# A change to a kernel

A Trainium2 kernel in raw Bass. Each change is traced through the code before it is run; then its result is given, and at the end why.

## The inputs

From the reference program:

~~~python
kernel_name = 'mk_gnn_resnorm_d4_gnn_r8_03eb74'
~~~

The reference program's inputs, by name, type and shape:

~~~text
x: float32 [1250, 1024]
src: int32 [21250]
dst: int32 [21250]
edge_type_8: int32 [21250]
L0_gnn_W: float32 [1024, 1024]
L0_gnn_b: float32 [1024]
L1_gnn_W_self0: float32 [1024, 1024]
L1_gnn_W_neigh0: float32 [1024, 1024]
L1_gnn_b0: float32 [1024]
L1_gnn_W_self1: float32 [1024, 1024]
L1_gnn_W_neigh1: float32 [1024, 1024]
L1_gnn_b1: float32 [1024]
L2_gnn_rms_w: float32 [1024]
L2_gnn_W_down: float32 [1024, 256]
L2_gnn_Wl: float32 [256, 256]
L2_gnn_Wr: float32 [256, 256]
L2_gnn_att: float32 [4, 64]
L2_gnn_W_up: float32 [256, 1024]
L3_gnn_weight: float32 [8, 1024, 1024]
L3_gnn_root: float32 [1024, 1024]
L3_gnn_bias: float32 [1024]
L3_gnn_w_gate: float32 [2048, 1024]
L3_gnn_b_gate: float32 [1024]
~~~

## The kernel

This version passes the check below. Parts that the changes do not touch are left out, as marked.

~~~python
from contextlib import ExitStack
import concourse.bass as bass
from concourse import mybir
F32 = mybir.dt.float32
F32R = mybir.dt.float32r
F16 = mybir.dt.float16
I32 = mybir.dt.int32
ALU = mybir.AluOpType
ACT = mybir.ActivationFunctionType
AX = mybir.AxisListType
N = 1250
D = 1024
NT = 10
EP = 128
ET = 167
E_LAST = 41
NREL = 8
ROWS = [128] * 9 + [98]
HW = [640, 610]
HC = [[(0, 384), (384, 256)], [(0, 384), (384, 226)]]
CH = [(0, 418), (418, 416), (834, 416)]
TPAD = 1280
RPAD = 10240
LN_EPS = 1e-5
RMS_EPS = 1e-6
NEG = -3.0e38
XS = 1024.0
# ... lines 28 to 34 stand in the diff
YS = 56.0
BH = 2 * NBR
NW = 8 * (16 - BH) + 16
NS, NU = 11, 4
def behind(t):
    return min(max(int(t / 20), 0), 33)
SPLIT2 = [behind(33 + 17.5 * (n - 2)) for n in range(16)]
SPLIT_WA = [behind(36 + 17.5 * (n + 1)) for n in range(16)]
SPLIT_SLAB = [behind((270, 270, 270, 270, 288, 288, 288, 288, 306, 306, 306)[q] if q < NS else
                     315 + 61.4 * ((q - NS) // 8) + 30.7 + 3.84 * ((q - NS) % 8 + 1)) for q in range(16 * NBR)]
class Signal:
    counted = False
    def __init__(self, h, step=1):
        self.h, self.step, self.n, self.at, self.total = h, step, 0, {}, 0
    def tick(self, *key):
        self.n += self.step
        self.at[key] = self.n
        return self.h, self.step
    def __call__(self, *key):
        return self.h, self.at[key] if Signal.counted else self.at.get(key, 0)
    def now(self):
        return self.h, self.n
class Banks:
    def __init__(self, tiles, nothing):
        self.tiles, self.of, self.former, self.out = tiles, {}, {}, {None: (nothing, 0)}
        self.start()
    def start(self):
        self.turn, self.holds = 0, [None] * 8
    def take(self, *key, n=8, b=None):
        if b is None:
            b = self.turn % n
            self.turn += 1
        self.of[key], self.former[key], self.holds[b] = b, self.holds[b], key
        return self.tiles[b]
    def empty(self, *key):
        return self.out[self.former[key]] if Signal.counted else self.out[None]
    def at(self, *key):
        return self.tiles[self.of.get(key, 0)]
    def taken_out(self, signal, *key):
        h, step = signal.tick("bank", *key)
        self.out[key] = signal.now()
        return h, step
class Waits:
    def __init__(self, e):
        self.e, self.seen = e, {}
    def wait_ge(self, h, v):
        if v > self.seen.get(h, 0):
            self.seen[h] = v
            self.e.wait_ge(h, v)
class Rehearsal:
    def op(self, *a, **k):
        return self
    wait_ge = then_inc = dma_start = indirect_dma_start = matmul = transpose = activation = mul = memset = op
    affine_select = iota = tensor_copy = tensor_tensor = tensor_scalar = scalar_tensor_tensor = tensor_reduce = op
    reciprocal = bn_stats = bn_aggr = op
def dedupe_groups(t0, n):
    return [list(range(g, min(g + 4, t0 + n))) for g in range(t0, t0 + n, 4)]
DUP0, DUP1 = ([(ts, slice(t0, min(t0 + n, ET)) if ts[-1] == min(t0 + n, ET) - 1 else None)
               for t0 in range(0, ET, n) for ts in dedupe_groups(t0, min(n, ET - t0))] for n in (17, 34))
def program(nc, x, xt, src, dst, ety, w0, b0, ws0, wn0, bb0, ws1, wn1, bb1, rmsw, wdown, wl, wr, att, wup, wupt,
            wrel, wslab, root, bias, wgate, bgate, out):
    ctx = ExitStack()
    with ctx:
        def at(name, shape, dt, kb):
            return nc.alloc_sbuf_tensor_at(name, shape, dt, offset=BASE + int(kb * KB))
        def dram(name, shape, dt=F32):
            return nc.dram_tensor(name, shape, dt, kind="Internal").ap()
        T0 = [dram(f"T0_{i}", (TPAD, N)) for i in range(3)]
        TR = dram("TR", (RPAD, N))
        EM = dram("EM", (TPAD, N * 4))
        X1 = dram("X1", (N, D))
        X2 = dram("X2", (N, D))
        HD = dram("HD", (N, D))
        ZD = dram("ZD", (N, D))
        BD = dram("BD", (N, N))
        XW = dram("XW", (2, 8, 128, N))
        WW = dram("WW", (2, 8, 128, 2, 2, 128))
        GD = dram("GD", (128, 2, N))
        XL = dram("XL", (N, 256))
        XR = dram("XR", (N, 256))
        UD = dram("UD", (NBR, N, D))
        VD = dram("VD", (NBR, 2, 128, D))
        XD = dram("XD", (2, 128, NT, D), F16)
        signals = []
        def steps(name):
            s = Signal(ctx.enter_context(nc.semaphore(name)))
            signals.append(s)
            return s
        def landed(name):
            s = Signal(ctx.enter_context(nc.semaphore(name)), 16)
            signals.append(s)
            return s
        P, V, A, G = steps("tensor_done"), steps("vector_done"), steps("scalar_done"), steps("gpsimd_done")
        edges, t0_fill0, b_in = landed("edges"), landed("t0_fill0"), landed("b_in")
# ... lines 129 to 135 stand in the diff
        z_in, x2_out = [landed(f"z_in{i}") for i in range(NZ)], [landed(f"x2_out{i}") for i in range(NZ)]
        wd_in, xl_out, ed_out = landed("wd_in"), landed("xl_out"), landed("ed_out")
        w2_in, wut_in = [landed(f"w2_in{i}") for i in range(3)], landed("wut_in")
        xw_out, ww_out = [landed(f"xw_out{i}") for i in range(3)], [landed(f"ww_out{i}") for i in range(2)]
        slab_w, u_out = [landed(f"slab_w{i}") for i in range(6)], [landed(f"u_out{i}") for i in range(NU)]
        u_in, v_in, xd_out, xd_in = [landed(f"u_in{i}") for i in range(4)], landed("v_in"), landed("xd_out"), landed("xd_in")
        rows_in, em_put = [landed(f"rows_in{i}") for i in range(2)], landed("em_put")
        em_in, bd_in = [landed(f"em_in{i}") for i in range(2)], [landed(f"bd_in{i}") for i in range(2)]
        wu_in, x2_in, bg_in, acc_in = landed("wu_in"), landed("x2_in"), landed("bg_in"), landed("acc_in")
        ws_in, gd_out, gd_in = [landed(f"ws_in{i}") for i in range(6)], landed("gd_out"), landed("gd_in")
        tr_in, w3_in = [landed(f"tr_in{i}") for i in range(NA)], [landed(f"w3_in{i}") for i in range(3)]
        xs_in, out_put = [landed(f"xs_in{i}") for i in range(3)], [landed(f"out_put{i}") for i in range(8)]
        psum = Banks([ctx.enter_context(nc.psum_tensor(f"ps{i}", [128, 512], F32)) for i in range(8)], P.h)
# ... lines 149 to 155 stand in the diff
        adr = at("adr", [EP, 2, ET], I32, 10.375)
        ef = at("ef", [EP, 3, ET], F32, 11.75)
        key = at("key", [EP, 2, ET], F32, 13.75)
        dup = at("dup", [EP, 2, ET], F32, 15.125)
        tt = [at(f"tt{i}", [128, 256], F32, 11.75 + i) for i in range(5)]
        trash_i = at("trash_i", [128, 2], I32, 17.5)
        trash = at("trash", [128, 2], F32, 17.53125)
        onesf = at("onesf", [128, 2], F32, 17.59375)
        rw = at("rw", [128, 8], F32, 17.625)
        brel = at("brel", [128, 8], F32, 17.65625)
        bg = at("bg", [128, 8], F32, 17.6875)
        ident16 = at("ident16", [128, 128], F16, 17.71875)
        deg = at("deg", [128, 10], F32, 17.96875)
        dis = at("dis", [128, 10], F32, 18.03125)
        dinv = at("dinv", [128, 10], F32, 18.09375)
        rms = at("rms", [128, 10], F32, 18.15625)
        t10 = at("t10", [128, 10], F32, 18.21875)
        mvb = at("mvb", [128, NT, 2], F32, 18.28125)
        rsd = at("rsd", [128, NT], F32, 18.375)
        vpe = at("vpe", [128, NT], F32, 18.4375)
        nmr = at("nmr", [128, NT], F32, 18.5)
        stb = at("stb", [128, NT, 4, 6], F32, 18.5625)
        onesb = at("onesb", [128, 128], F32R, 18.5625)
        O = 19.5
        eqj = at("eqj", [EP, 8, EP], F16, O + 186.25)
        wt = at("wt", [128, 8, D], F32, O + 40)
# ... lines 182 to 188 stand in the diff
        ylo = at("ylo", [128, NT, D], F32R, O + 80)
        xT = at("xT", [128, 8, N], F32, O)
        xtl = at("xtl", [128, 8, N], F32R, O)
        xth = at("xth", [128, 8, N], F32R, O + 39.25)
        am = at("am", [128, NT, N], F32R, O + 78.5)
        zt = [at(f"zt{i}", [128, D], F32, kb) for i, kb in enumerate((3, 11.75, O + 128, O + 132))]
        hhi = at("hhi", [128, NT, 256], F32R, O + 127.5)
        hlo = at("hlo", [128, NT, 256], F32R, O + 137.5)
        wb = [at(f"wb{i}", [128, 2, 8, 256], F32R, O + 147.5 + 16 * i) for i in range(2)]
        wp = [at(f"wp{i}", [128, 8, 128], F32, O + 179.5 + 4 * i) for i in range(2)]
        lt = [at(f"lt{i}", [128, D], F32, O + 163.5 + 4 * i) for i in range(NL)]
        zl = [at(f"zl{i}", [128, D], F32, kb) for i, kb in enumerate(
            (11.75, O + 147.5, O + 151.5, O + 155.5, O + 159.5, O + 179.5, O + 183.5))]
        t3 = [at("t31", [128, 256], F32, 1), at("t32", [128, 256], F32, 2), tt[4]]
        wd = at("wd", [128, 8, 256], F32, O + 127.5)
        wlr = at("wlr", [128, 2, 2, 256], F32, O + 135.5)
        xd = at("xd", [128, 2, N], F32, O + 94.5)
        wds = at("wds", [128, 2, 8, 256], F32R, O + 78.5)
        xlx = at("xlx", [128, NT, 4, 65], F32, O + 150)
        xrn = at("xrn", [128, NT, 256], F32, O + 160.25)
        atb = at("atb", [128, 256], F32, O + 171)
        zg = at("zg", [128, NT, 256], F32, O + 104.5)
        zh = at("zh", [128, NT, 256], F32, O + 114.5)
        ed = at("ed", [128, NT, 4], F32, O + 187.5)
        wraw2 = [at(f"wraw2{i}", [128, 8, 128], F32, O + 172.25 + 4 * i) for i in range(3)]
        whl2 = [at(f"whl2{i}", [128, 2, 8, 128], F32R, O + 78.5 + 8 * i) for i in range(3)]
        wut = at("wut", [128, 8, 256], F32, O + 104.5)
        wus = at("wus", [128, 2, 8, 256], F32R, O + 112.5)
        ones = at("ones", [128, 128], F32, 0.5)
        wmean = at("wmean", [128, 256], F32, 15.75)
# ... lines 219 to 231 left out
        ee = at("ee", [EP, ET, 4], F32, O + 184.5)
# ... lines 233 to 264 left out
        on = [at(f"on{i}", [128, D], F32, O + 80 + 4 * i) for i in range(2)]
# ... lines 266 to 268 left out
        gw = [at(f"wt{i}", [128, 2, 2, 128], F32R, O + (103, 180.25)[i]) for i in range(2)]
# ... lines 270 to 279 left out
        def tensor(pe):
# ... lines 281 to 299 left out
            def project(n):
# ... lines 301 to 303 left out
                w.wait_ge(*paced[0]("w0"))
                w.wait_ge(*paced[1]("w0"))
                w.wait_ge(*psum.empty("y", n))
                sum_of(ps[0:r, :], [(xin[:, k, 128 * i:128 * i + r], wt[:, k, c]) for k in range(8)]).then_inc(*P.tick("y", n))
# ... lines 308 to 317 left out
            for k in range(NT):
# ... lines 319 to 323 left out
                w.wait_ge(*V("bp", k))
                for c, (c0, cn) in enumerate(CH):
                    i = pe.matmul(rs[c][:, 0:cn], onesb[0:r, :], bp[0:r, k, c0:c0 + cn], start=(k == 0), stop=(k == NT - 1))
# ... lines 327 to 334 left out
            for i in range(NT):
                r = ROWS[i]
                for j in range(2):
                    ps = psum.take("z", i, j)
                    w.wait_ge(*psum.empty("z", i, j))
                    for k in range(NT):
                        w.wait_ge(*V("y", k, j))
                        for q, y in enumerate((yhi, ylo)):
                            ins = pe.matmul(ps[0:r, :], bp[0:ROWS[k], k, 128 * i:128 * i + r],
# ... lines 344 to 351 left out
            for d in TURN_D:
                r = ROWS[d]
                for g in range(3):
                    ps = psum.take("am", d, g)
                    w.wait_ge(*psum.empty("am", d, g))
                    turn(ps, [(ps[0:ROWS[k], 128 * m:128 * m + r], bp[0:r, d, 128 * k:128 * k + ROWS[k]].bitcast(F32),
# ... lines 358 to 443 left out
            for g in range(BH):
                for m0 in (0, 6):
                    for m in range(m0, m0 + 6):
                        psum.take("u", g, m)
                    for k in range(8):
                        t = sl[(8 * g + k) % NS]
                        w.wait_ge(*V("slab", 8 * g + k))
                        for m in range(m0, m0 + 6):
# ... lines 452 to 465 left out
                            elif m == 11:
                                i.then_inc(*P.tick("slab", 8 * g + k))
                P.at["slab", 8 * g + 7] = P.at["u", g, 11]
# ... lines 469 to 644 left out
        def rsqrt(dve, w, y, v, t, *key):
# ... lines 646 to 652 left out
            dve.tensor_scalar(out=t, in0=t, scalar1=-0.5, scalar2=1.5, op0=ALU.mult, op1=ALU.add).then_inc(*V.tick())
            w.wait_ge(*V.now())
            dve.tensor_tensor(y, y, t, ALU.mult).then_inc(*V.tick("rsqrt", *key))
        def rstd(dve, w, stage, i0, i1):
            w.wait_ge(*V.now())
            dve.tensor_scalar(out=vpe[:, i0:i1], in0=mvb[:, i0:i1, 1], scalar1=LN_EPS, scalar2=None,
                              op0=ALU.add).then_inc(*V.tick("vpe", stage, i0))
# ... lines 660 to 666 left out
        def vector(dve):
# ... lines 668 to 678 left out
            dve.scalar_tensor_tensor(out=key[:, 0, :], in0=ef[:, 1, :], scalar=float(N), in1=ef[:, 0, :],
                                     op0=ALU.mult, op1=ALU.add).then_inc(*V.tick())
            dve.scalar_tensor_tensor(out=key[:, 1, :], in0=ef[:, 2, :], scalar=float(N), in1=ef[:, 0, :],
                                     op0=ALU.mult, op1=ALU.add).then_inc(*V.tick())
            w.wait_ge(*V.now())
            dve.scalar_tensor_tensor(out=key[:, 1, :], in0=key[:, 1, :], scalar=float(N), in1=ef[:, 1, :],
                                     op0=ALU.mult, op1=ALU.add).then_inc(*V.tick("key"))
            eq_turn = [0]
            def equal_keys(n, ts, whole):
# ... lines 688 to 690 left out
                for m, t in enumerate(ts):
# ... lines 692 to 694 left out
                    dve.tensor_scalar(out=eqj[:, j, :], in0=pv, scalar1=key[:, n, t:t + 1], scalar2=0.0, op0=ALU.is_equal,
                                      op1=ALU.add, accum_out=cnt[:, n, t:t + 1]).then_inc(*V.tick())
                    s = psum.taken_out(V, "eq", n, ts[0]) if t == ts[-1] else V.tick()
                    dve.scalar_tensor_tensor(out=eqj[:, j + 1, :], in0=pv, scalar=key[:, n, t:t + 1], in1=lmask[0:EP, 0:EP],
                                             op0=ALU.is_equal, op1=ALU.mult, accum_out=dup[:, n, t:t + 1]).then_inc(*s)
                if whole is None:
                    return
                s = whole
                w.wait_ge(*V.now())
                dve.tensor_scalar(out=dup[:, n, s], in0=dup[:, n, s], scalar1=1.0, scalar2=None, op0=ALU.min).then_inc(*V.tick())
                dve.tensor_scalar(out=ef[:, n, s], in0=key[:, n, s], scalar1=trash[0:EP, n:n + 1], scalar2=-1.0,
                                  op0=ALU.subtract, op1=ALU.mult).then_inc(*V.tick())
                w.wait_ge(*V.now())
                dve.tensor_tensor(ef[:, n, s], ef[:, n, s], dup[:, n, s], ALU.mult).then_inc(*V.tick())
                w.wait_ge(*V.now())
                dve.tensor_tensor(adr[:, n, s], ef[:, n, s], key[:, n, s], ALU.add).then_inc(*V.tick("adr", n, ts[-1]))
            def project(n):
                i, j = n // 2, n % 2
                r, c = ROWS[i], slice(512 * j, 512 * j + 512)
                w.wait_ge(*P("y", n))
                w.wait_ge(*b_in("b0"))
                dve.tensor_tensor(yraw[0:r, i, c], psum.at("y", n)[0:r, :], bc[0:r, c], ALU.add).then_inc(
                    *psum.taken_out(V, "y", n))
            for ts, whole in DUP0:
                equal_keys(0, ts, whole)
            dve.memset(mvb[:, :, :], 1.0).then_inc(*V.tick())
            more = iter(DUP1)
            for n in range(16):
                project(n)
                for ts, whole in [g for _, g in zip(range(3), more)]:
                    equal_keys(1, ts, whole)
            for ts, whole in more:
                equal_keys(1, ts, whole)
            dve.tensor_copy(onesb[:, :], onesf[:, 0:1].broadcast_to([128, 128])).then_inc(*V.tick("onesb"))
# ... lines 729 to 745 stand in the diff
                if k == 0:
                    for n in range(16, 20):
                        project(n)
            w.wait_ge(*V.now())
            dve.memset(dgp[:, :, :], 0.0).then_inc(*V.tick())
            w.wait_ge(*P("rowsum"))
            for i in range(NT):
                m = 0
                for c, (c0, cn) in enumerate(CH):
                    lo, hi = max(128 * i, c0), min(128 * i + ROWS[i], c0 + cn)
                    if lo < hi:
                        w.wait_ge(*V.now())
                        dve.scalar_tensor_tensor(
                            out=dgj[:, m, 0:hi - lo], in0=psum.at("rowsum", c)[:, lo - c0:hi - c0], scalar=1.0,
                            in1=ident[:, lo - 128 * i:hi - 128 * i], op0=ALU.mult, op1=ALU.mult,
                            accum_out=dgp[:, m, i:i + 1]).then_inc(*V.tick())
                        m += 1
            for c in range(3):
                psum.out["rowsum", c] = V.now()
            w.wait_ge(*V.now())
            dve.tensor_tensor(dgp[:, 0, :], dgp[:, 0, :], dgp[:, 1, :], ALU.add).then_inc(*V.tick())
            w.wait_ge(*V.now())
            dve.tensor_copy(deg[:, 0:9], dgp[:, 0, 0:9]).then_inc(*V.tick())
            dve.tensor_copy(deg[0:98, 9:10], dgp[0:98, 0, 9:10]).then_inc(*V.tick("deg"))
            rsqrt(dve, w, dis[:, :], deg[:, :], t10[:, :], "dis")
            w.wait_ge(*V("rsqrt", "dis"))
            for j in range(2):
                c = slice(512 * j, 512 * j + 512)
                for i in range(NT):
                    r = ROWS[i]
# ... lines 776 to 779 left out
            w.wait_ge(*V("bp", 9))
            dve.tensor_scalar(out=dinv[:, 0:9], in0=dinv[:, 0:9], scalar1=1.0, scalar2=None, op0=ALU.max).then_inc(*V.tick())
            dve.tensor_scalar(out=dinv[0:98, 9:10], in0=dinv[0:98, 9:10], scalar1=1.0, scalar2=None,
                              op0=ALU.max).then_inc(*V.tick())
            w.wait_ge(*V.now())
            dve.reciprocal(dinv[:, 0:9], dinv[:, 0:9]).then_inc(*V.tick())
            dve.reciprocal(dinv[0:98, 9:10], dinv[0:98, 9:10]).then_inc(*V.tick("dinv"))
# ... lines 787 to 795 left out
            for i in range(NT):
                r, a = ROWS[i], i % NX
                w.wait_ge(*x_in[a](i))
                for j in range(2):
                    c = slice(512 * j, 512 * j + 512)
                    w.wait_ge(*P("z", i, j))
                    dve.scalar_tensor_tensor(out=zt[a][0:r, c], in0=psum.at("z", i, j)[0:r, :], scalar=dis[0:r, i:i + 1],
                                             in1=zt[a][0:r, c], op0=ALU.mult, op1=ALU.add).then_inc(
# ... lines 804 to 844 left out
            def finish_inner(q, i):
# ... lines 846 to 851 left out
                dve.tensor_tensor(tt[a][0:r, :], ps[0:r, 0:256], bc[0:r, cq], ALU.add).then_inc(*V.tick())
                w.wait_ge(*V.now())
                dve.scalar_tensor_tensor(out=tt[a][0:r, :], in0=ps[0:r, 256:512], scalar=dinv[0:r, i:i + 1], in1=tt[a][0:r, :],
                                         op0=ALU.mult, op1=ALU.add).then_inc(*psum.taken_out(V, "so", 0, q, i))
# ... lines 856 to 861 left out
            def finish_outer(q, i):
# ... lines 863 to 867 left out
                dve.tensor_tensor(o, o, bc[0:r, cq], ALU.add).then_inc(*V.tick())
                w.wait_ge(*P("so", 1, q, i))
                w.wait_ge(*V.now())
                dve.tensor_tensor(o, o, ps[0:r, 0:256], ALU.add).then_inc(*V.tick())
                w.wait_ge(*V.now())
                dve.scalar_tensor_tensor(out=o, in0=ps[0:r, 256:512], scalar=dinv[0:r, i:i + 1], in1=o, op0=ALU.mult,
                                         op1=ALU.add).then_inc(*psum.taken_out(V, "so", 1, q, i))
# ... lines 875 to 881 left out
            w.wait_ge(*V("dinv"))
            for s in x1_out:
                w.wait_ge(*s("last"))
            w.wait_ge(*bd_out("bd"))
# ... lines 886 to 930 left out
            dve.tensor_scalar(out=vpe[:, :], in0=t10[:, :], scalar1=RMS_EPS, scalar2=None, op0=ALU.add).then_inc(*V.tick("rmsv"))
# ... lines 932 to 934 left out
            for s in x2_out:
                w.wait_ge(*s("last"))
# ... lines 937 to 947 left out
            for i in range(NT):
                r = ROWS[i]
                w.wait_ge(*V.now())
                dve.tensor_tensor(zg[0:r, i, :].rearrange("p (h d) -> p h d", h=4), xlx[0:r, i, :, 0:64],
                                  xrn[0:r, i, :].rearrange("p (h d) -> p h d", h=4), ALU.add).then_inc(*V.tick())
# ... lines 953 to 958 left out
                dve.tensor_reduce(out=ed[0:r, i, :], in_=zg[0:r, i, :].rearrange("p (h d) -> p h d", h=4), axis=AX.X,
                                  op=ALU.add).then_inc(*V.tick("ed", i))
            dve.memset(ones[:, :], 1.0).then_inc(*V.tick("ones"))
            for s in (*t_out, *t_in):
                w.wait_ge(*s("last"))
# ... lines 964 to 981 left out
            def low_slab(q):
                t = sl[q % NS]
                w.wait_ge(*A("slab", q))
                dve.tensor_tensor(t[:, 1, :], sw[q % 6][:, :], t[:, 0, :].bitcast(F32), ALU.subtract).then_inc(*V.tick("slab", q))
# ... lines 986 to 989 left out
            for b, t0 in enumerate(range(0, ET, NB)):
                a, m = b % 2, min(NB, ET - t0)
                zl_, zr_, to = gl[a][:, 0:m, :], gr[a][:, 0:m, :], ee[:, t0:t0 + m, :].rearrange("p m h -> p (m h)")
                w.wait_ge(*rows_in[a](b))
                dve.tensor_tensor(zl_, zl_, zr_, ALU.add).then_inc(*V.tick())
# ... lines 995 to 1001 left out
                dve.tensor_reduce(out=to, in_=zl_.rearrange("p m (h d) -> p (m h) d", h=4), axis=AX.X,
                                  op=ALU.add).then_inc(*V.tick("ee", b))
# ... lines 1004 to 1027 left out
            def normalise(i):
# ... lines 1029 to 1031 left out
                dve.tensor_scalar(out=rd[0:r, a, :], in0=pv[:, :, 64], scalar1=1e-16, scalar2=None, op0=ALU.add).then_inc(*V.tick())
# ... lines 1033 to 1040 left out
            for s in (xl_out, ed_out, *xw_out, *ww_out):
                w.wait_ge(*s("last"))
# ... lines 1043 to 1066 left out
            for s in em_in:
                w.wait_ge(*s("last"))
# ... lines 1069 to 1076 left out
            for i in range(NT):
                r = ROWS[i]
                for j in range(2):
                    c = slice(512 * j, 512 * j + 512)
                    w.wait_ge(*P("z3", i, j))
                    dve.tensor_tensor(z3[i][0:r, c], psum.at("z3", i, j)[0:r, :], z3[i][0:r, c], ALU.add).then_inc(
# ... lines 1083 to 1100 left out
            for h in range(2):
                if h == 0:
                    rest_x3(range(5))
                for o in range(8):
                    n = 8 * h + o
                    for o0, cn in HC[h]:
# ... lines 1107 to 1111 left out
                        dve.tensor_tensor(av, psum.at("root", n, o0)[:, 0:cn], av, ALU.add).then_inc(*t)
# ... lines 1113 to 1137 left out
            def build(r):
# ... lines 1139 to 1145 left out
                for i in range(NT):
                    w.wait_ge(*u_in[2 * (r % 2) + i // 5](r))
                    for j in range(2):
# ... lines 1149 to 1154 left out
                        dve.tensor_tensor(ty[a][0:rk, :], psum.at("y3", r, i, j)[0:rk, :], uu[r % 2][0:rk, i, j, :],
                                          ALU.add).then_inc(*t)
# ... lines 1157 to 1168 left out
            def add_to_acc(n, rel, h, o):
                for c, (o0, cn) in enumerate(HC[h]):
# ... lines 1171 to 1178 left out
                    if rel == 0:
                        w.wait_ge(*bg_in("bg"))
                        w.wait_ge(*G("root", 8 * h + o))
                        dve.scalar_tensor_tensor(out=av, in0=tmp[q][:, 0:cn], scalar=brel[:, o:o + 1], in1=av, op0=ALU.add,
                                                 op1=ALU.add).then_inc(*V.tick())
                    else:
                        dve.tensor_tensor(av, tmp[q][:, 0:cn], av, ALU.add).then_inc(*V.tick())
# ... lines 1186 to 1217 left out
            def statistics(i):
                for j in range(2):
                    to = on[i % 2] if i < 5 else on_end[i - 5]
                    w.wait_ge(*A("out", i, j))
                    dve.bn_stats(stb[0:ROWS[i], i, j, :], to[0:ROWS[i], 512 * j:512 * j + 512]).then_inc(*V.tick())
                aggregate(i, 2)
            def put_out(i0, i1):
                rstd(dve, w, "rs4", i0, i1)
                for i in range(i0, i1):
                    if i % 2 == 0:
                        r, to = ROWS[i], on[i % 2] if i < 5 else on_end[i - 5]
                        w.wait_ge(*V.now())
                        dve.tensor_scalar(out=to[0:r, :], in0=to[0:r, :], scalar1=mvb[0:r, i, 0:1], scalar2=rsd[0:r, i:i + 1],
                                          op0=ALU.subtract, op1=ALU.mult).then_inc(*V.tick("out", i))
            for h in range(2):
# ... lines 1233 to 1239 left out
                for o in range(8):
                    s = 8 * (16 + h - BH) + o
                    xa = xs[(8 * h + o) % 3]
                    for c, (o0, cn) in enumerate(HC[h]):
# ... lines 1244 to 1251 left out
                        dve.scalar_tensor_tensor(out=zz[q][:, 0:cn], in0=psum.at("zg", h, o, c)[:, 0:cn], scalar=bg[:, o:o + 1],
                                                 in1=xa[:, o0:o0 + cn], op0=ALU.add, op1=ALU.add).then_inc(*t)
                        w.wait_ge(*A("tanh", h, o, c))
                        w.wait_ge(*P("x3", h, o, c))
                        dve.scalar_tensor_tensor(out=tmp[q][:, 0:cn], in0=px[:, 0:cn], scalar=-1.0 / XS, in1=tmp[q][:, 0:cn],
                                                 op0=ALU.mult, op1=ALU.add).then_inc(*V.tick())
# ... lines 1258 to 1262 left out
                        dve.scalar_tensor_tensor(out=av, in0=px[:, 0:cn], scalar=2.0 / XS, in1=zz[q][:, 0:cn], op0=ALU.mult,
                                                 op1=ALU.add).then_inc(*t)
# ... lines 1265 to 1273 left out
        def scalar(act):
# ... lines 1275 to 1309 left out
            for s in x1_out:
                s.at["last",] = s.n
# ... lines 1312 to 1325 left out
            def high_weights(layer, n, q):
                for m in range(2):
                    a = w_turn[0] % 2
                    w.wait_ge(*w_in[a](w_turn[0]))
                    if m == 0:
                        if layer == 0 and q == 0:
                            w.wait_ge(*P("am", 5 if n == 0 else 7, 2))
                            w.wait_ge(*bd_out("bd"))
# ... lines 1334 to 1377 left out
            for s in x1_out:
                w.wait_ge(*s("last"))
# ... lines 1380 to 1406 left out
            for s in t_out:
                s.at["last",] = s.n
# ... lines 1409 to 1422 left out
            for s in x2_out:
                s.at["last",] = s.n
            root_of(rms[:, :], vpe[:, :], V("rmsv"), "rms")
            for i in range(NT):
# ... lines 1427 to 1430 left out
                act.dma_start(XR[128 * i:128 * i + r, :], xrn[0:r, i, :]).then_inc(*xl_out.tick("last"))
            w.wait_ge(*em_fill("em"))
            for i in range(NT):
                r, a0 = ROWS[i], 128 * i * (N + 1)
                w.wait_ge(*V("ed", i))
                act.dma_start(diag[a0:a0 + (r - 1) * (N + 1) + 1:N + 1, :], ed[0:r, i, :]).then_inc(*ed_out.tick("last"))
# ... lines 1437 to 1443 left out
            for s in t_out:
                w.wait_ge(*s("last"))
            def high_slab(q):
                if q < 2:
                    w.wait_ge(*V("wus"))
                elif q < 4:
                    w.wait_ge(*xl_out("last"))
# ... lines 1451 to 1453 left out
                elif q == NS - 1:
                    for s in ww_out:
                        w.wait_ge(*s("last"))
                else:
                    w.wait_ge(*P("slab", q - NS))
                w.wait_ge(*slab_w[q % 6](q))
                copy(sl[q % NS][:, 0, :], sw[q % 6][:, :], "slab", q)
            def put_u(g, m):
                n, r, j, rm = 12 * g + m, g // 2, g % 2, ROWS[m] if m < NT else 128
                a, c = n % NU, slice(512 * j, 512 * j + 512)
                to = UD[r, 128 * m:128 * m + rm, c] if m < NT else VD[r, m - NT, :, c]
# ... lines 1465 to 1470 left out
                act.dma_start(to, ue[a][0:rm, :]).then_inc(*u_out[a].tick(n))
# ... lines 1472 to 1506 left out
            for s in (*xw_out, *ww_out):
                s.at["last",] = s.n
            for q in range(8, NS):
                high_slab(q)
            for s in xw_out:
                w.wait_ge(*s("last"))
# ... lines 1513 to 1519 left out
            for s in u_out:
                s.at["last",] = s.n
# ... lines 1522 to 1637 left out
            def to_rows(i):
                r, to = ROWS[i], on[i % 2] if i < 5 else on_end[i - 5]
                for j in range(2):
# ... lines 1641 to 1648 left out
                    act.activation(to[0:r, 512 * j:512 * j + 512], psum.at("out", i, j)[0:r, :], ACT.Copy).then_inc(*t)
            def put_out(i0, i1):
                root_of(rsd[:, i0:i1], vpe[:, i0:i1], V("vpe", "rs4", i0), "rs4", i0)
                for i in range(i0, i1):
                    if i % 2:
                        r, to = ROWS[i], on[i % 2] if i < 5 else on_end[i - 5]
                        w.wait_ge(*V("rs4", i0))
                        w.wait_ge(*A.now())
                        act.activation(to[0:r, :], to[0:r, :], ACT.Identity, scale=rsd[0:r, i:i + 1],
# ... lines 1658 to 1678 left out
            for i0, i1 in ((5, 8), (8, 10)):
                for i in range(i0, i1):
                    to_rows(i)
                put_out(i0, i1)
        def gpsimd(pool):
            w = Waits(pool)
            pool.memset(ei[:, :, :], 0).then_inc(*G.tick("ei"))
            pool.memset(zero_w[:, :], 0.0).then_inc(*G.tick("zero_w"))
            pool.memset(neg[:, :], NEG).then_inc(*G.tick("neg"))
            pool.memset(ident[:, :], 0.0).then_inc(*G.tick("ident"))
            pool.memset(lmask[:, :], 1.0).then_inc(*G.tick("lmask"))
            w.wait_ge(*G("ident"))
            pool.affine_select(out=ident[:, :], in_=ident[:, :], compare_op=ALU.not_equal, fill=1.0, base=0,
                               pattern=[[-1, 128]], channel_multiplier=1).then_inc(*G.tick())
            w.wait_ge(*G("lmask"))
            pool.affine_select(out=lmask[:, :], in_=lmask[:, :], compare_op=ALU.is_gt, fill=0.0, base=0,
                               pattern=[[-1, 128]], channel_multiplier=1).then_inc(*G.tick())
            pool.iota(trash_i[:, 0:1], pattern=[[0, 1]], base=N * N, channel_multiplier=1).then_inc(*G.tick())
            pool.iota(trash_i[:, 1:2], pattern=[[0, 1]], base=NREL * N * N, channel_multiplier=1).then_inc(*G.tick())
            pool.memset(onesf[:, :], 1.0).then_inc(*G.tick("const"))
            w.wait_ge(*V("ef"))
            for n, v in ((1, N), (2, NREL)):
                pool.affine_select(out=ef[:, n, :], in_=ef[:, n, :], compare_op=ALU.is_gt, fill=float(v),
                                   base=ET * (EP - 1) + E_LAST, pattern=[[-1, ET]], channel_multiplier=-ET).then_inc(
                    *G.tick("ef"))
            def add_counts(table, n, t, bound):
                flat = table.rearrange("a b -> (a b)").rearrange("(c d) -> c d", d=1)
                return pool.indirect_dma_start(
                    out=flat, out_offset=bass.IndirectOffsetOnAxis(ap=adr[:, n, t:t + 1], axis=0),
                    in_=cnt[:, n, t:t + 1], in_offset=None, bounds_check=bound, oob_is_err=True, compute_op=ALU.add)
            for t, n in enumerate(ORDER):
# ... lines 1710 to 1717 stand in the diff
            for s in t0_add:
                s.at["last",] = s.n
            for f in tr_fill:
                w.wait_ge(*f("tr"))
            for t in range(ET):
                w.wait_ge(*tr_add.now())
                w.wait_ge(*V("adr", 1, min(t // 34 * 34 + 33, ET - 1)))
                add_counts(TR, 1, t, RPAD * N - 1).then_inc(*tr_add.tick("last"))
            def put_logits(t):
                w.wait_ge(*V("ee", t // NB))
                w.wait_ge(*ed_out("last"))
                w.wait_ge(*em_put.now())
                pool.indirect_dma_start(
                    out=diag, out_offset=bass.IndirectOffsetOnAxis(ap=adr[:, 0, t:t + 1], axis=0),
                    in_=ee[:, t, :], in_offset=None, bounds_check=TPAD * N - 1, oob_is_err=True).then_inc(*em_put.tick("last"))
            w.wait_ge(*xl_out("last"))
            for t in range(ET):
                a, m = (t // NB) % 2, t % NB
                if t // NB >= 2:
                    w.wait_ge(*V("ee", t // NB - 2))
                for to, table, row in ((gl, XL, 0), (gr, XR, 1)):
                    pool.indirect_dma_start(
                        out=to[a][:, m, :], out_offset=None, in_=table,
                        in_offset=bass.IndirectOffsetOnAxis(ap=ei[:, row, t:t + 1], axis=0)).then_inc(
                        *rows_in[a].tick(t // NB))
                if t >= LAG:
                    put_logits(t - LAG)
            for t in range(ET - LAG, ET):
                put_logits(t)
            for i, h in heads:
# ... lines 1748 to 1775 left out
                if n < 2:
                    w.wait_ge(*P("wm", 15, 7, 1))
                    w.wait_ge(*V("u"))
                else:
                    w.wait_ge(*P("zg", (n - 2) // 8, (n - 2) % 8, 1))
                pool.dma_start(gw[o % 2][:, :, :, :], WW[1, o]).then_inc(*ws_in[o % 2].tick("gate", h, o))
                u, xa = HW[h], xs[n % 3]
                w.wait_ge(*xs_in[n % 3](n))
                pool.tensor_tensor(xa[:, 0:u], xa[:, 0:u], rsb[:, 640 * h:640 * h + u], ALU.mult).then_inc(*G.tick("xs", h, o))
            load_g(0)
            for h in range(2):
                load_gate(h, 0)
                load_gate(h, 1)
                if h:
                    load_g(1)
                for o in range(6):
                    load_gate(h, o + 2)
        def sync(sp):
            w = Waits(sp)
            def fill(table, value, r0, r1):
                u = value.shape[1]
                n = (r1 - r0) // 128 * (table.shape[1] // u)
                return sp.dma_start(table[r0:r1, :].rearrange("(p a) (b f) -> p (a b) f", p=128, f=u),
                                    value[:, None, :].broadcast_to([128, n, u]), allow_slow_non_contiguous=False)
            def bias_rows(v):
                return sp.dma_start(bc[:, :], v.rearrange("(a n) -> a n", a=1).broadcast_to([128, D]))
            w.wait_ge(*G("ei"))
            for n, a in enumerate((src, dst, ety)):
                whole = ET * (EP - 1)
                sp.dma_start(ei[0:EP - 1, n, :], a[0:whole].rearrange("(p t) -> p t", t=ET)).then_inc(*edges.tick())
                sp.dma_start(ei[EP - 1:EP, n, 0:E_LAST], a[whole:whole + E_LAST].rearrange("(p t) -> p t", p=1)).then_inc(
# ... lines 1807 to 1835 stand in the diff
            def load_x(i):
                sp.dma_start(zt[i % NX][0:ROWS[i], :], x[128 * i:128 * i + ROWS[i], :]).then_inc(*x_in[i % NX].tick(i))
            for i in range(NX):
                load_x(i)
            for i in range(NT):
                if i > 0 and i + 3 < NT:
                    w.wait_ge(*P("xT", i - 1, 1))
                    w.wait_ge(*x1_out[(i - 1) % NX](i - 1))
                    load_x(i + 3)
            w_turn = [0]
            def load_weights(layer, n, q):
                for m in range(2):
                    a = w_turn[0] % 2
                    if w_turn[0] < 2:
                        w.wait_ge(*P("am", 9, 2))
                        w.wait_ge(*bd_out("bd"))
                    else:
                        w.wait_ge(*V("wp", w_turn[0] - 2))
                    sp.dma_start(wp[a][:, :, :], sage_weights[layer][n][2 * q + m]).then_inc(*w_in[a].tick(w_turn[0]))
                    w_turn[0] += 1
            def load_h(i):
                a = i % NL
                if i < NL:
                    w.wait_ge(*P("so", 0, 3, 9))
                else:
                    w.wait_ge(*P("hT", i - NL, 1))
                for s in t_out:
                    w.wait_ge(s.h, s.at.get(("hd", i), 0))
                sp.dma_start(lt[a][0:ROWS[i], :], HD[128 * i:128 * i + ROWS[i], :]).then_inc(*h_in[a].tick(i))
            def x1_for(q, i):
                r, cq = ROWS[i], slice(256 * q, 256 * q + 256)
# ... lines 1867 to 1902 left out
            for s in x1_out:
                w.wait_ge(*s("last"))
# ... lines 1905 to 1907 left out
            for q in range(4):
                for i in range(NT):
                    if q > 0 and i in (1, 4, 7):
                        c = 3 * q - 3 + i // 3
                        w.wait_ge(*G("neg"))
                        fill(EM, neg, 128 * c, 128 * c + 128).then_inc(*em_fill.tick())
# ... lines 1914 to 1917 left out
            fill(EM, neg, 1152, 1280).then_inc(*em_fill.tick("em"))
# ... lines 1919 to 1933 left out
            for s in t_in:
                s.at["last",] = s.n
# ... lines 1936 to 1956 left out
            for s in x2_out:
                w.wait_ge(*s("last"))
# ... lines 1959 to 1979 left out
            for s in (xl_out, ed_out, *xw_out, *ww_out, *u_out):
                w.wait_ge(*s("last"))
            w.wait_ge(*em_put("last"))
# ... lines 1983 to 1990 left out
            for s in em_in:
                s.at["last",] = s.n
# ... lines 1993 to 2018 left out
            w.wait_ge(*tr_add("last"))
# ... lines 2020 to 2077 left out
            def put_out(i0, i1):
                for i in range(i0, i1):
                    r, to = ROWS[i], on[i % 2] if i < 5 else on_end[i - 5]
                    w.wait_ge(*(A("outn", i) if i % 2 else V("out", i)))
                    sp.dma_start(out[128 * i:128 * i + r, :], to[0:r, :]).then_inc(*out_put[i % 2 if i < 5 else i - 2].tick(i))
# ... lines 2083 to 2148 left out
~~~

## The check

Each version is built for the chip and then run in the instruction-level simulator with its race detector on. The run must end, and the outputs must be finite and agree with the reference within bounds. A version can fail by a data race, a semaphore race, a deadlock, NaN or inf, wrong values, a read of memory that it has not written, or a refusal by the build. The simulator fills memory that was never written with NaN and refuses most reads of bytes that still belong to an earlier tile.

## Change 1, to the kernel above

~~~diff
--- before.py
+++ after.py
@@ -28,7 +28,8 @@
 KB = 1024
 BASE = 16512
 NX, NL, NZ, NB, NPT, NA, LAG = 4, 4, 7, 5, 11, 3, 8
-ORDER = ([0] * 9 + [0, 1] * 9 + [1, 2, 0] * ET)[:ET]
+EARLY = ET - 11
+ORDER = ([0] * 4 + [0, 1] * 4 + [1, 2, 0] * ET)[:EARLY] + ([1, 2] * ET)[:ET - EARLY]
 TURN_D = (8, 9, 2, 3, 4, 5, 6, 7, 0, 1)
 HALVES = [(h, rel) for rel in range(NREL) for h in range(2)]
 NBR = 3
@@ -129,7 +130,8 @@
         paced = [landed(f"paced{i}") for i in range(2)]
         tr_fill, em_fill = [landed(f"tr_fill{i}") for i in range(2)], landed("em_fill")
         t0_add, tr_add = [landed(f"t0_add{i}") for i in range(3)], landed("tr_add")
-        slab_in, bd_out = [landed(f"slab_in{i}") for i in range(5)], landed("bd_out")
+        early_in = landed("early_in")
+        slab_in, bd_out = [landed(f"slab_in{i}") for i in range(4)], landed("bd_out")
         x_in, x1_out = [landed(f"x_in{i}") for i in range(NX)], [landed(f"x1_out{i}") for i in range(NX)]
         w_in, t_out = [landed(f"w_in{i}") for i in range(2)], [landed(f"t_out{i}") for i in range(5)]
         t_in, h_in = [landed(f"t_in{i}") for i in range(5)], [landed(f"h_in{i}") for i in range(NL)]
@@ -149,7 +151,7 @@
         ident = at("ident", [128, 128], F32, 0)
         lmask = at("lmask", [128, 128], F32, 0.5)
         neg = at("neg", [128, 250], F32, 2)
-        zero_w = at("zero_w", [128, N], F32, 200.46875)
+        zero_w = at("zero_w", [128, N], F32, 19.5 + 131.5)
         bc = at("bc", [128, D], F32, 3)
         ei = at("ei", [EP, 3, ET], I32, 7)
         cnt = at("cnt", [EP, 2, ET], F32, 9)
@@ -182,7 +184,7 @@
         xin = at("xin", [128, 8, N], F32, O + 72)
         yraw = at("yraw", [128, NT, D], F32, O)
         bp = at("bp", [128, NT, N], F32R, O + 137)
-        slab = [at(f"slab{i}", [128, N], F32, O + 111.5 + 5 * i) for i in range(5)]
+        slab = [at(f"slab{i}", [128, N], F32, O + 111.5 + 5 * i) for i in range(4)]
         dgj = at("dgj", [128, 2, 128], F32, O + 120)
         dgp = at("dgp", [128, 2, NT], F32, O + 121)
         yhi = at("yhi", [128, NT, D], F32R, O + 40)
@@ -729,17 +731,16 @@
             dve.memset(deg[:, :], 1.0).then_inc(*V.tick())
             for k in range(NT):
                 r = ROWS[k]
-                s0, s1, s2 = (slab[(3 * k + n) % 5] for n in range(3))
-                w.wait_ge(*slab_in[3 * k % 5](3 * k))
-                w.wait_ge(*slab_in[(3 * k + 1) % 5](3 * k + 1))
-                dve.tensor_tensor(s0[0:r, :], s0[0:r, :], s1[0:r, :], ALU.add).then_inc(*V.tick("slab1", k))
+                s1, s2 = (slab[(2 * k + n) % 4] for n in range(2))
+                w.wait_ge(*early_in("early"))
+                w.wait_ge(*slab_in[2 * k % 4](2 * k))
+                dve.tensor_tensor(s1[0:r, :], s1[0:r, :], bp[0:r, k, :].bitcast(F32), ALU.add).then_inc(*V.tick())
                 w.wait_ge(*V.now())
-                w.wait_ge(*slab_in[(3 * k + 2) % 5](3 * k + 2))
-                if k == 9:
-                    for f in tr_fill:
-                        w.wait_ge(*f("tr"))
-                dve.scalar_tensor_tensor(out=bp[0:r, k, :], in0=s0[0:r, :], scalar=1.0, in1=s2[0:r, :], op0=ALU.mult,
-                                         op1=ALU.add, accum_out=dinv[0:r, k:k + 1]).then_inc(*V.tick("slab02", k))
+                w.wait_ge(*slab_in[(2 * k + 1) % 4](2 * k + 1))
+                t = V.tick("slab2", k)
+                V.at["slab1", k] = V.n
+                dve.scalar_tensor_tensor(out=bp[0:r, k, :], in0=s1[0:r, :], scalar=1.0, in1=s2[0:r, :], op0=ALU.mult,
+                                         op1=ALU.add, accum_out=dinv[0:r, k:k + 1]).then_inc(*t)
                 w.wait_ge(*V.now())
                 blk = bp[0:r, k, 128 * k:128 * k + r]
                 dve.tensor_tensor(blk, blk.bitcast(F32), ident[0:r, 0:r], ALU.add).then_inc(*V.tick("bp", k))
@@ -1710,8 +1711,7 @@
                 if n == 0:
                     w.wait_ge(*t0_fill0("t0"))
                 else:
-                    w.wait_ge(*paced[0]("t0", n))
-                    w.wait_ge(*paced[1]("t0", n))
+                    w.wait_ge(*paced[n - 1]("t0"))
                 w.wait_ge(*t0_add[n].now())
                 w.wait_ge(*V("adr", 0, min(t // 17 * 17 + 16, ET - 1)))
                 add_counts(T0[n], 0, t, TPAD * N - 1).then_inc(*t0_add[n].tick(t))
@@ -1807,29 +1807,31 @@
                     *edges.tick("edges"))
             w.wait_ge(*G("zero_w"))
             fill(T0[0], zero_w, 0, TPAD).then_inc(*t0_fill0.tick("t0"))
-            for n in range(36):
+            for i in (1, 2):
+                fill(T0[i], zero_w, 0, TPAD).then_inc(*paced[i - 1].tick("t0"))
+            for n in range(16):
                 s = paced[n % 2]
                 w.wait_ge(*s.now())
-                if n < 20:
-                    i, c = 1 + n // 10, n % 10
-                    fill(T0[i], zero_w, 128 * c, 128 * c + 128).then_inc(*s.tick("t0", i))
-                else:
-                    k, to, of = (n - 20) // 2, (xin, wt)[n % 2], (xt, w0)[n % 2]
-                    sp.dma_start(to[:, k, :], of[:, k, :]).then_inc(*s.tick("w0"))
+                k, to, of = n // 2, (xin, wt)[n % 2], (xt, w0)[n % 2]
+                sp.dma_start(to[:, k, :], of[:, k, :]).then_inc(*s.tick("w0"))
             bias_rows(b0).then_inc(*b_in.tick("b0"))
             for c in range(80):
-                f, t = tr_fill[c % 2], 40 + 3 * c // 2
+                f, t = tr_fill[c % 2], 34 + 3 * c // 2
                 w.wait_ge(*f.now())
                 w.wait_ge(*t0_add[ORDER[t]](t))
                 fill(TR, zero_w, 128 * c, 128 * c + 128).then_inc(*f.tick("tr"))
-            for u in range(30):
-                k, n = u // 3, u % 3
+            w.wait_ge(*t0_add[0]("last"))
+            for k in range(NT):
+                sp.dma_start(bp[0:ROWS[k], k, :].bitcast(F32), T0[0][128 * k:128 * k + ROWS[k], :]).then_inc(
+                    *early_in.tick("early"))
+            for u in range(20):
+                k, n = u // 2, 1 + u % 2
                 w.wait_ge(*t0_add[n]("last"))
-                if u >= 5:
-                    w.wait_ge(*V("slab1" if (u - 5) % 3 == 1 else "slab02", (u - 5) // 3))
+                if u >= 4:
+                    w.wait_ge(*V("slab2" if n == 2 else "slab1", (u - 4) // 2))
                 elif u == 0:
                     w.wait_ge(*P("y", 15))
-                sp.dma_start(slab[u % 5][0:ROWS[k], :], T0[n][128 * k:128 * k + ROWS[k], :]).then_inc(*slab_in[u % 5].tick(u))
+                sp.dma_start(slab[u % 4][0:ROWS[k], :], T0[n][128 * k:128 * k + ROWS[k], :]).then_inc(*slab_in[u % 4].tick(u))
             w.wait_ge(*V("bp", 9))
             for k in range(NT):
                 sp.dma_start(BD[128 * k:128 * k + ROWS[k], :], bp[0:ROWS[k], k, :].bitcast(F32)).then_inc(*bd_out.tick("bd"))
~~~

### Trace

1. The diff, hunk by hunk.
- Constants: `EARLY = 156`. `ORDER` becomes `[0]*4 + [0,1]*4 + [1,2,0]*...` cut at 156, then 11 entries of `[1,2]`.
- Semaphores: `early_in` is new and `slab_in` shrinks from 5 to 4.
- `zero_w` moves from 200.46875 KB to 19.5 + 131.5 = 151 KB, which is O+131.5.
- `slab` shrinks from 5 to 4 tiles.
- Vector loop: the T0[0] addend now comes from `bp[0:r, k, :]`, two slabs serve each k, and the `tr_fill` wait at `k == 9` is gone.
- GpSimd: for n > 0 it waits on `paced[n - 1]("t0")`.
- Sync: T0[1] and T0[2] are each filled by one DMA, 16 paced loads follow, TR fills start from t = 34, ten loads go into `bp`, and there are 20 slab loads.

2. ORDER by hand. The prefix has 4 + 8 = 12 entries, and 144 more in threes reach 156. Index 155 is the last of a triple, so it is table 0. Indices 156 to 166 are 1,2,...,1. Thus `t0_add[0]("last")` is the add at t = 155. The first table-1 add is at t = 5. TR fills use `t = 34 + 3 * c // 2`: c = 0 gives 34, c = 40 gives 94, c = 79 gives 34 + 118 = 152. All lie inside 167, and each waits on the semaphore of its own table. Adds of one table are serialised by `w.wait_ge(*t0_add[n].now())`, so an intermediate value can be met only one way. Closed.

3. Fill shape. `fill(T0[i], zero_w, 0, TPAD)` gives n = 1280 // 128 * 1 = 10, with the destination viewed as 128 x 10 x 1250 and the source broadcast to the same shape. T0[0] is already filled this way. Do the `paced` counts mix? T0[1] brings paced[0] to 16 and T0[2] brings paced[1] to 16. The loads then run `w.wait_ge(*s.now())` first: n = 0 waits paced[0] at 16, n = 2 at 32, n = 14 at 128, ending at 144. No two DMAs are in flight on one semaphore. GpSimd's wait for 16 means the fill alone. Closed.

4. Slab rotation. u = 0,1 use slots 0,1 for k = 0 (T0[1], T0[2]); u = 2,3 use slots 2,3 for k = 1. u = 4 (n = 1) overwrites slot 0 and waits `"slab1"`, k = 0. u = 5 overwrites slot 1 and waits `"slab2"`, k = 0. u = 18 waits slab1 at k = 7, and u = 19 slab2 at k = 7, whose slots were (14, 15) % 4 = 2, 3, matching 18 % 4 and 19 % 4. `V.at["slab1", k] = V.n` is set after the tick, so it names the final scalar_tensor_tensor, the last reader of both slabs. Per-slot semaphores have one load in flight. Closed.

5. The loads into `bp`. Who writes these bytes before the vector read? `sp.dma_start(bp[0:ROWS[k], k, :].bitcast(F32), T0[0]...)` writes rows 0:r and all 1250 columns, after `t0_add[0]("last")`. Ten DMAs bring `early_in` to 160, and `w.wait_ge(*early_in("early"))` asks for all 160. With only the complete total awaited, sharing the semaphore is sound. The vector instruction reads `bp` as F32, then `V.now()` orders the overwrite at the same k. The matmul still reads `bp` only after its F32R write and `V("bp", k)`. Dtypes are both 4 bytes. Closed.

6. Could a cycle arise? Sync reaches the TR fills after issuing all `xin`, `wt` and `b0` loads, so `project` 0 to 15 can proceed. The `adr` 0 groups precede `project` on VectorE, so the T0 adds advance to t = 166 without any `tr_fill` wait. Slab loads need only those adds, `P("y", 15)` and earlier vector ticks. The printed lines hold no cycle.

7. Addresses. `zero_w` takes 5000 bytes, 4.883 KB: O+131.5 to O+136.383. slab3 is at O+126.5 to O+131.383, and `bp` starts at O+137. The old place, O+180.969 to O+185.852, overlapped `bp[:, 9, :]` (O+180.945 to O+185.828), which is what the removed `k == 9` wait protected. The DVE write of `bp` row 9 is therefore free of `zero_w` now, and so are the early loads.

8. Which tile inherits the new place? `zt` offsets are `(3, 11.75, O + 128, O + 132)`, 4 KB each. zt[2] spans O+128 to O+132 and covers the first 0.5 KB of `zero_w`. zt[3] spans O+132 to O+136, wholly inside it. Both are written by `load_x(2)` and `load_x(3)` in `for i in range(NX)`. Are the `zero_w` readers finished by then?

9. The last readers are the TR fills. `w.wait_ge(*f.now())` before c = 78 covers tr_fill[0] up to c = 76 (39 x 16 = 624), and before c = 79 covers tr_fill[1] up to c = 77. Fills 78 and 79 bring each to 640, and no printed sync line before `load_x` waits for 640. Sync then waits `t0_add[...]("last")`, `P("y", 15)`, slab ticks and `V("bp", 9)`.

10. Does any of those carry the fill completion indirectly? GpSimd waits `for f in tr_fill: w.wait_ge(*f("tr"))` only after all T0 adds, so `t0_add` at its last value says nothing of it. The printed vector chain up to `("bp", 9)` waits on `early_in`, `slab_in` and P, among others; the `tr_fill` wait there was removed. TensorE's own early waits are partly left out; its printed projection waits are `paced` and `psum.empty`.

11. Is issue on one queue enough? Fills 78 and 79 and `load_x` all come from SP. The Trainium skill (DMA: Bandwidth & Descriptors) says nothing orders DMAs across the 16 engines, and that the completion semaphore is the ordering an author has. Its per-queue guarantee, that earlier reads have finished when a later descriptor completes, covers one engine only. The fill source is 128 partitions and `load_x` writes 128, but a fill read on one engine and a write on another remain possible. The kernel itself guards this same pattern: `bp` read by the BD store, then `wp` loaded on the same queue, with `w.wait_ge(*bd_out("bd"))` between. No `tr_fill` wait stands on SP between fill 79 and `load_x(3)`.

12. Weighing. Arithmetic, counts, slab rotation and the new `bp` staging hold. The fault is write-after-read on O+131.5 to O+136: fills c = 78 and 79 reading `zero_w` against `load_x(2)` and `load_x(3)`. In time the fills would probably be done long before, so values would likely be right, but no `tr_fill` wait establishes it. The forecast is a report from the race detector; the remaining doubt is an unprinted wait or a detector that orders same-queue transfers.

Verdict before the run: it fails with a data race (chance of passing: 12 in 100).

### Result

The version passed the check.

## Why change 1 passed

A near version failed with a data race:

~~~text
RaceCondition: Single-core race (core 0)
WRITE(bp_87) without proper synchronization with prior op READ(zero_w_52) that updates tr_fill0 to 608, but this WRITE only waited on tr_fill0 >= 592. Both are SDMA packets (numbered per (queue, engine) ring, over the whole run, in the order their producers registered them): prior is packets on HWDGE queue of SP (qSPDynamicHW) engines 0,1,2,3,4,5,6,7,8,9,10,11,12,13,14,15 (#136 on engine 0); current is packets on HWDGE queue of SP (qSPDynamicHW) engines 0,1,2,3,4,5,6,7,8,9,10,11,12,13 (#139 on engine 0): the two DMAs spray these bytes over their engines differently (or the simulator does not k [cut]
[cut]
~~~

From that version to this one (the hunks that bear on the fault; 5 others are left out):

~~~diff
--- before.py
+++ after.py
@@ -152,5 +152,5 @@
         lmask = at("lmask", [128, 128], F32, 0.5)
         neg = at("neg", [128, 250], F32, 2)
-        zero_w = at("zero_w", [128, N], F32, 200.46875)
+        zero_w = at("zero_w", [128, N], F32, 19.5 + 131.5)
         bc = at("bc", [128, D], F32, 3)
         ei = at("ei", [EP, 3, ET], I32, 7)
@@ -732,18 +732,14 @@
             for k in range(NT):
                 r = ROWS[k]
-                s0, s1, s2 = (slab[(3 * k + n) % 5] for n in range(3))
-                w.wait_ge(*slab_in[3 * k % 5](3 * k))
+                s1, s2 = (slab[(2 * k + n) % 4] for n in range(2))
                 w.wait_ge(*early_in("early"))
-                dve.tensor_tensor(s0[0:r, :], s0[0:r, :], bp[0:r, k, :].bitcast(F32), ALU.add).then_inc(*V.tick())
+                w.wait_ge(*slab_in[2 * k % 4](2 * k))
+                dve.tensor_tensor(s1[0:r, :], s1[0:r, :], bp[0:r, k, :].bitcast(F32), ALU.add).then_inc(*V.tick())
                 w.wait_ge(*V.now())
-                w.wait_ge(*slab_in[(3 * k + 1) % 5](3 * k + 1))
-                dve.tensor_tensor(s0[0:r, :], s0[0:r, :], s1[0:r, :], ALU.add).then_inc(*V.tick("slab1", k))
-                w.wait_ge(*V.now())
-                w.wait_ge(*slab_in[(3 * k + 2) % 5](3 * k + 2))
-                if k == 9:
-                    for f in tr_fill:
-                        w.wait_ge(*f("tr"))
-                dve.scalar_tensor_tensor(out=bp[0:r, k, :], in0=s0[0:r, :], scalar=1.0, in1=s2[0:r, :], op0=ALU.mult,
-                                         op1=ALU.add, accum_out=dinv[0:r, k:k + 1]).then_inc(*V.tick("slab02", k))
+                w.wait_ge(*slab_in[(2 * k + 1) % 4](2 * k + 1))
+                t = V.tick("slab2", k)
+                V.at["slab1", k] = V.n
+                dve.scalar_tensor_tensor(out=bp[0:r, k, :], in0=s1[0:r, :], scalar=1.0, in1=s2[0:r, :], op0=ALU.mult,
+                                         op1=ALU.add, accum_out=dinv[0:r, k:k + 1]).then_inc(*t)
                 w.wait_ge(*V.now())
                 blk = bp[0:r, k, 128 * k:128 * k + r]
@@ -1813,32 +1808,29 @@
             w.wait_ge(*G("zero_w"))
             fill(T0[0], zero_w, 0, TPAD).then_inc(*t0_fill0.tick("t0"))
-            for n in range(46):
+            for i in (1, 2):
+                fill(T0[i], zero_w, 0, TPAD).then_inc(*paced[i - 1].tick("t0"))
+            for n in range(16):
                 s = paced[n % 2]
                 w.wait_ge(*s.now())
-                if n < 20 or n >= 36:
-                    i, c = (1 + n // 10, n % 10) if n < 20 else (3, n - 36)
-                    fill(T0[i], zero_w, 128 * c, 128 * c + 128).then_inc(*s.tick("t0", i))
-                else:
-                    k, to, of = (n - 20) // 2, (xin, wt)[n % 2], (xt, w0)[n % 2]
-                    sp.dma_start(to[:, k, :], of[:, k, :]).then_inc(*s.tick("w0"))
+                k, to, of = n // 2, (xin, wt)[n % 2], (xt, w0)[n % 2]
+                sp.dma_start(to[:, k, :], of[:, k, :]).then_inc(*s.tick("w0"))
             bias_rows(b0).then_inc(*b_in.tick("b0"))
             for c in range(80):
-                f, t = tr_fill[c % 2], 40 + 3 * c // 2
+                f, t = tr_fill[c % 2], 34 + 3 * c // 2
                 w.wait_ge(*f.now())
                 w.wait_ge(*t0_add[ORDER[t]](t))
                 fill(TR, zero_w, 128 * c, 128 * c + 128).then_inc(*f.tick("tr"))
-                k = c - 66
-                if 0 <= k < NT:
-                    w.wait_ge(*t0_add[3]("last"))
-                    sp.dma_start(bp[0:ROWS[k], k, :].bitcast(F32), T0[3][128 * k:128 * k + ROWS[k], :]).then_inc(
-                        *early_in.tick("early"))
-            for u in range(30):
-                k, n = u // 3, u % 3
+            w.wait_ge(*t0_add[0]("last"))
+            for k in range(NT):
+                sp.dma_start(bp[0:ROWS[k], k, :].bitcast(F32), T0[0][128 * k:128 * k + ROWS[k], :]).then_inc(
+                    *early_in.tick("early"))
+            for u in range(20):
+                k, n = u // 2, 1 + u % 2
                 w.wait_ge(*t0_add[n]("last"))
-                if u >= 5:
-                    w.wait_ge(*V("slab1" if (u - 5) % 3 == 1 else "slab02", (u - 5) // 3))
+                if u >= 4:
+                    w.wait_ge(*V("slab2" if n == 2 else "slab1", (u - 4) // 2))
                 elif u == 0:
                     w.wait_ge(*P("y", 15))
-                sp.dma_start(slab[u % 5][0:ROWS[k], :], T0[n][128 * k:128 * k + ROWS[k], :]).then_inc(*slab_in[u % 5].tick(u))
+                sp.dma_start(slab[u % 4][0:ROWS[k], :], T0[n][128 * k:128 * k + ROWS[k], :]).then_inc(*slab_in[u % 4].tick(u))
             w.wait_ge(*V("bp", 9))
             for k in range(NT):
~~~

The weak place is `zero_w`, which the last TR fills still read when SP loads its next buffers.

In the near version `zero_w` lay at 200.46875 KB (O+180.969 to O+185.852), over `bp` row 9 (O+180.945 to O+185.828). The load with k = 9 followed fill c = 75. Fill c = 74 brings `tr_fill0` to 608, while SP had waited only for 592: the message's numbers. The fill has 128 partitions on 16 engines; the 98-row load used engines 0 to 13. The message names this differing spray. The vector wait at `k == 9` came too late to hold back SP's load.

Now `at("zero_w", [128, N], F32, 19.5 + 131.5)` ends at O+136.383, below `bp` at O+137 and above slab3's end at O+131.383. No short-row load in the printed handover meets it.

Its next printed SP writers are `load_x(2)` and `load_x(3)`, with 128 rows each. The skill's DMA page gives 16 engines and the same partition-to-engine map for both transfers, and says a later descriptor's completion on one engine's queue guarantees that earlier ones finished reading. That covers this read-then-write without a final `tr_fill` wait. Whether the detector accepts the pair for this reason is open; the pass does not print it. The chip is not run.

The trace in hindsight. Step 11 went wrong: "a fill read on one engine and a write on another remain possible". It cited the read guarantee but never worked out the spray. `fill(TR, ...)` has 128 outermost on both sides with n = 1, and `ROWS[2]` and `ROWS[3]` are 128, so partition p lies on engine 8*(p >> 6) + ((p >> 2) & 7) in both. The map and the guarantee together close the pair.

Its precedent, `w.wait_ge(*bd_out("bd"))`, is a different case: the BD store of `bp` row 9 has 98 rows, and `wp` (from O+179.5) is loaded with 128, so those sprays differ.

Step 12 named detector ordering only as a leftover doubt, called the pair a fault, and forecast a data race that the run did not report. Steps 7 to 9 have the addresses and counts right. Step 7 found the decisive move but linked it only to the vector write and "the early loads" in passing, without the 98-row load that would have raced at the old address.

To carry over. When a buffer read by late DMAs is moved under another DMA's destination on the same HWDGE queue, and both are plain copies, compare the engine spray of both transfers partition by partition: equal sprays order an earlier read before the later write, while for a 98-row tile against a 128-row one the spray gives no such order, and the completion wait does. This does not cover a read of what an earlier DMA wrote.
